# A change to a kernel

A Trainium2 kernel in raw Bass. Each change is traced through the code before it is run; then its result is given, and at the end why.

## The inputs

From the reference program:

~~~python
kernel_name = 'mk_adaln_ffn_d2_seqx_r4_05a06f'
~~~

The reference program's inputs, by name, type and shape:

~~~text
x: float32 [16, 256, 512]
cond_2048: float32 [16, 512]
L0_cond_rms_weight: float32 [512]
L0_cond_Wk: float32 [512, 512]
L0_cond_Wo: float32 [512, 512]
L0_cond_ln_gamma: float32 [512]
L0_cond_ln_beta: float32 [512]
L0_ffn_w_gate: float32 [2048, 512]
L0_ffn_w_up: float32 [2048, 512]
L0_ffn_w_down: float32 [512, 2048]
L1_cond_W_ih: float32 [512, 1536]
L1_cond_W_hh: float32 [512, 1536]
L1_cond_b_ih: float32 [1536]
L1_cond_b_hh: float32 [1536]
L1_ffn_W: float32 [512, 512]
L1_ffn_bias: float32 [512]
L1_ffn_rw1: float32 [64, 512]
L1_ffn_rb1: float32 [64]
L1_ffn_rw2: float32 [32, 64]
L1_ffn_rb2: float32 [32]
L1_ffn_A: float32 [16, 16, 512]
L1_ffn_B: float32 [16, 512, 16]
L1_ffn_gates: float32 [16]
~~~

## The kernel

This version passes the check below. Parts that the changes do not touch are left out, as marked.

~~~python
from contextlib import ExitStack
import concourse.bass as bass
from concourse import mybir
F32 = mybir.dt.float32
BF16 = mybir.dt.bfloat16
F16 = mybir.dt.float16
F8 = mybir.dt.float8e4
U32 = mybir.dt.uint32
U16 = mybir.dt.uint16
U8 = mybir.dt.uint8
ALU = mybir.AluOpType
ACT = mybir.ActivationFunctionType
AX_X = mybir.AxisListType.X
P = 128
B, T, D = 16, 256, 512
STEPS = P // B
TILES = T // STEPS
KD = D // P
FF = 2048
NF = FF // D
MXB = 32
GATES = 3 * D
HB = KD * B
GATE_R, GATE_Z, GATE_N = range(3)
EXPERTS, RANK, HID = 16, 16, 64
XA = EXPERTS * RANK
ROUTE = XA + HID
BLOCKS = P // B
XRING = 8
SUM_PARTS = 10
ATTENTION = 10
FIRST_HOP = SUM_PARTS - 1
FIRST_SLOT = FIRST_HOP + ATTENTION
PIECE = 1024
PIECES = 3 * FF * D // P // PIECE
EXP_MASK = 0x7F800000
EXP_MASK_HIGH = 0x7F80
TO_F8 = 2.0 ** -5
SHRUNK = 2.0 ** 4
W_GREW = 2.0
PART_PRODUCTS = ((0, 0), (0, 1), (1, 0))
TINY = 2.0 ** -120
ROUND_SLOPE = 80.0
ROUND_LEAST = 185.0
ROUND_UNIT = 2.0 ** 3
MOST_ROUND = (ROUND_UNIT * (255 + ROUND_LEAST)) ** 2
W_CLIP = 3.0
FILL_UPS = 10
AHEAD = 2
SCALED = 2.0 ** 13
LEAST = 2.0 ** -40
FILLS = 7
def count(tile, per_tile, more=0):
    if tile < 0:
        return 0
    if tile >= TILES:
        return TILES * per_tile
    return tile * per_tile + more
def wait(engine, sem, value):
    if value > 0:
        engine.wait_ge(sem, value)
def blocked(ap):
    return ap.rearrange("p (n k) -> p n k", k=MXB)
def spread(ap):
    return ap.unsqueeze(2).broadcast_to([P, ap.shape[1], MXB])
def build(nc, x_steps, h0, ident, pick, block_mask, iota, rms_w, query, WkT, WoT, gamma, beta,
          ffn_w, W_ih, W_hh, b_ih, b_hh, WL, bias, rb1, rw2T, rb2, gates, BT, x1_dram, out):
    with ExitStack() as ctx:
        def sb(name, shape, dt=F32):
            return ctx.enter_context(nc.sbuf_tensor(name, shape, dt))
        def sem(name):
            return ctx.enter_context(nc.semaphore(name))
        def bank(name):
            return ctx.enter_context(nc.psum_tensor(name, [P, 512], F32))
        ps_wide = ctx.enter_context(nc.psum_tensor("ps_rn_turn", [P, 1024], F32))
# ... lines 76 to 92 left out
        S_W, S_H, S_WH, S_INV = (scale[:, i:i + 1] for i in range(4))
        scale_half = sb("scale_half", [P, 4])
        HALF_S_H, HALF_S_INV = scale_half[:, 1:2], scale_half[:, 3:4]
        scale_l = sb("scale_l", [P, 4])
        S_I, S_L, L_INV, S_WH_BY_I = (scale_l[:, i:i + 1] for i in range(4))
        scale_x = sb("scale_x", [P, 2])
        S_X, X_TO_WH = (scale_x[:, i:i + 1] for i in range(2))
        idf, idb = sb("idf", [P, P]), sb("idb", [P, P], BF16)
        iota_b = sb("iota_b", [P, EXPERTS])
        rb1_b, rb2_b, gates_b = sb("rb1_b", [P, HID]), sb("rb2_b", [P, EXPERTS]), sb("gates_b", [P, EXPERTS])
        rw2_sb = sb("rw2_sb", [HID, EXPERTS])
        minus_half = sb("minus_half", [P, 1])
        xin, xs, xn, xg = sb("xin", [P, D]), sb("xs", [P, D]), sb("xn", [P, D]), sb("xg", [P, D])
        stats, mv, ve, rstd = sb("stats", [P, 6]), sb("mv", [P, 2]), sb("ve", [P, 1]), sb("rstd", [P, 1])
        qam, qe, qe16, qinv = (sb(n, [P, D // MXB]) for n in ("qam", "qe", "qe16", "qinv"))
        q8, q8c = sb("q8", [P, D], F8), sb("q8c", [P, D], BF16)
        qx = sb("qx", [P, D], BF16)
        qxT = [sb(f"qxT{u}", [P, KD, P], BF16) for u in range(2)]
        sg_gs = sb("sg_gs", [P, 2 * D])
        gs, inter = [sg_gs[:, u * D:(u + 1) * D] for u in range(2)], sb("inter", [P, D])
        fam, fe, fe16, finv = (sb(n, [P, D // MXB]) for n in ("fam", "fe", "fe16", "finv"))
        f8, f8c = sb("f8", [P, D], F8), sb("f8c", [P, D], BF16)
        qf = sb("qf", [P, D], BF16)
        qfT = sb("qfT", [P, NF * KD, P], BF16)
        xres, x1 = sb("xres", [P, D]), sb("x1", [P, D])
        x1T = sb("x1T", [P, 2, KD, P], F16)
        row_max = sb("row_max", [P, 1])
        x_max, x_clamped, x_inverse = (sb(x, [1, 1]) for x in ("x_max", "x_clamped", "x_inverse"))
        x_row, ones_b = sb("x_row", [1, 2], BF16), sb("ones_b", [1, P], BF16)
        row_power = sb("row_power", [P, 1], BF16)
        gi = sb("gi", [P, 2 * 3 * STEPS * HB])
        h = sb("h", [P, HB])
        hx_first = sb("hx_first", [P, 2 * KD, B], F16)
        r_half, r_pre, z_half, z_pre = (sb(x, [P, HB]) for x in ("r_half", "r_pre", "z_half", "z_pre"))
        hn_half, hn, r_tanh, z_tanh = (sb(x, [P, HB]) for x in ("hn_half", "hn", "r_tanh", "z_tanh"))
        rn, n_pre, n, less_z, zh, zn = (sb(x, [P, HB]) for x in ("rn", "n_pre", "n", "less_z", "zh", "zn"))
        hT = [sb(f"hT{u}", [P, 2 * KD, P], F16) for u in range(2)]
        x1_in_bias, y = sb("x1_in_bias", [P, 2 * D]), sb("y", [P, D])
        x1_in, x1_bias = x1_in_bias[:, 0:D], x1_in_bias[:, D:2 * D]
        xa = sb("xa", [P, ROUTE])
        hid_pre, hid = sb("hid_pre", [P, HID]), sb("hid", [P, HID])
        hidT = sb("hidT", [HID, P])
        lg0, lg = sb("lg0", [P, EXPERTS]), sb("lg", [P, EXPERTS])
        top, top_at, at_f = sb("top", [P, 8]), sb("top_at", [P, 8], U32), sb("at_f", [P, 8])
        gap, gap_tanh, share = sb("gap", [P, 1]), sb("gap_tanh", [P, 1]), sb("share", [P, 2])
        c0, c1, coeff = (sb(x, [P, EXPERTS]) for x in ("c0", "c1", "coeff"))
        wxa = sb("wxa", [P, XA])
        wxaT = sb("wxaT", [P, XA // P, P])
        wst = [stage[:, 0:PIECE], sg_gs[:, 0:PIECE]]
        wih_staged = [x[:, u * GATES:(u + 1) * GATES] for x in (gi, stage) for u in range(2)]
        qfT_flat = qfT[:, :, :].rearrange("p k n -> p (k n)")
        wy = [gi[:, u * PIECE:(u + 1) * PIECE] for u in range(3)]
        w_abs = [stage[:, PIECE + u * PIECE // 4:PIECE + (u + 1) * PIECE // 4].bitcast(U8) for u in range(2)]
        w_round, round_least = ps_wide[:, :], sb("round_least", [P, 1])
        wqn = [qfT_flat[:, u * PIECE:(u + 1) * PIECE] for u in range(2)]
        wam, w_least = ps_gi[:, 0:MXB], ps_gi[:, MXB:2 * MXB]
        winv = [sb(f"winv{u}", [P, PIECE // MXB]) for u in range(2)]
        wsc = [sb(f"wsc{u}", [P, PIECE // MXB]) for u in range(4)]
        wih_flat = wih[:, 0:KD, :].rearrange("p k n -> p (k n)")
        whh_flat = whh[:, :, :, :].rearrange("p k u n -> p (k u n)").bitcast(F32)
        xtile = [wih_flat[:, u * D:(u + 1) * D] for u in range(XRING)]
        wk_sb = wih_flat[:, XRING * D:XRING * D + KD * D].rearrange("p (k n) -> p k n", k=KD)
        wo_sb = whh_flat[:, 0:KD * D].rearrange("p (k n) -> p k n", k=KD)
        br, brT, keys, qw, rw_b, q_b = (whh_flat[:, KD * D + i * D:KD * D + (i + 1) * D] for i in range(6))
        pick_sb = inter
        sq, kq = xs, xn
        attT = xg
        maskA, A = sb("maskA", [P, P]), sb("A", [P, P])
        ssq, dot, ms, rinv, score = (sb(x, [P, 1]) for x in ("ssq", "dot", "ms", "rinv", "score"))
        row = [sb(f"row{u}", [1, P])[:, :] for u in range(3)]
        rowm, rows_, rowr = sb("rowm", [1, B]), sb("rows_", [1, B]), sb("rowr", [1, B])
        acol = sb("acol", [P, 1])
        row_sums, most = sb("row_sums", [P, 3, KD]), sb("most", [P, 2])
        unused = x1_in_bias[:, :].bitcast(BF16)
        most_all, least, power, inverse = (sb(x, [1, 2]) for x in ("most_all", "least", "power", "inverse"))
        scale_row, scale_row_l, ones_row = sb("scale_row", [1, 4]), sb("scale_row_l", [1, 4]), sb("ones_row", [1, P])
        least_l, product = sb("least_l", [1, 2]), sb("product", [1, 2])
        first_consts, consts = sem("first_consts_loaded"), sem("consts_loaded")
        CONSTS, att_consts = 13, sem("attention_consts_loaded")
        xt_loaded = [sem(f"xtile_loaded{u}") for u in range(XRING)]
        wkwo_loaded, whh_loaded, wih_loaded, wl_loaded, bt_loaded = (
            sem(x) for x in ("wk_wo_loaded", "whh_loaded", "wih_loaded", "wl_loaded", "bt_loaded"))
        h0_loaded, filled = sem("h0_loaded"), sem("filled")
        most_dve, most_mm, scale_mm, scale_kept = (
            sem(x) for x in ("scale_steps", "maxima_in_rows", "scale_spread", "scale_kept"))
        whh_hi, whh_lo, wih_hi, wih_lo, wl_hi, wl_lo = (
            sem(x) for x in ("whh_high_part", "whh_low_part", "wih_high_part", "wih_low_part", "wl_high_part",
                             "wl_low_part"))
        x_small, x_row_ok, x_row_mm, x_scale_mm, x_scale_ok, x_hi = (
            sem(x) for x in ("x1_scale_steps", "x1_row_ready", "x1_maxima_in_row", "x1_scale_spread", "x1_scale_ready",
                             "x1T_high_part"))
        summed, summed_w = sem("tile_in_block_sums"), sem("weight_row_sums")
        at_pe, at_act, at_dve, at_pool = sem("att_pe"), sem("att_act"), sem("att_dve"), sem("att_pool")
        w_loaded = [sem(f"w_piece_loaded{u}") for u in range(2)]
        w_small, w_y, w_abs_ok = sem("w_scales"), sem("w_scaled"), sem("w_absolute")
        w_round_ok, w_added = sem("w_rounding_ready"), sem("w_rounding_added")
        w_q, w_out, w_mm, w_ev = sem("w_rounded"), sem("w_quantised"), sem("w_turned"), sem("w_kept")
        c_dve = sem("consts_computed")
        xin_loaded, xs_done, q_stat, ve_done, rstd_done = (
            sem(x) for x in ("xin_loaded", "xs_done", "q_stats", "q_var_eps", "q_rstd"))
        xn_done, xg_done, xb_done = sem("q_normed"), sem("q_times_gamma"), sem("q_plus_beta")
        q_small, q8_done, q8c_done, qx_done = sem("q_scales"), sem("q8_done"), sem("q8_clipped"), sem("qx_done")
        qx_turned = [sem(f"qx_turned{u}") for u in range(2)]
        gate_mm, up_mm, gs_done, inter_done = (
            sem(x) for x in ("gate_mm", "up_mm", "gate_silu", "inter_done"))
        f_small, f8_done, f8c_done, qf_done = sem("f_scales"), sem("f8_done"), sem("f8_clipped"), sem("qf_done")
        qf_turned, d_mm = [sem(f"qf_turned{n}") for n in range(NF)], sem("down_mm")
        xres_loaded, x1_done, x1_stored, x_mm, x_ev = (
            sem(x) for x in ("xres_loaded", "x1_done", "x1_stored", "x1_turned", "x1T_ready"))
        gi_mm, gi_ev = sem("gi_mm"), sem("gi_ready")
        rn_mm, z_mm, r_half_ok, z_half_ok, hn_half_ok, r_pre_ok, z_pre_ok, hn_ok = (
            sem(x) for x in ("rn_mm", "z_mm", "r_half", "z_half", "hn_half", "r_pre_ready", "z_pre_ready", "hn_ready"))
        r_ok, z_ok, rn_ok, n_pre_ok, n_ok, zh_ok, zn_ok, h_ok, hx_hi, hx_ok = (
            sem(x) for x in ("r_ready", "z_ready", "rn_ready", "n_pre_ready", "n_ready", "z_times_h_ready",
                             "z_less_one_times_n_ready", "h_ready", "h_high_part", "h_parts_ready"))
        x1in_loaded, x1b_done = sem("x1_in_loaded"), sem("x1_bias_ready")
        la_mm, xa_ok, hp_ok, hid_ok, hidT_mm, hidT_ok, lg_mm = (
            sem(x) for x in ("route_mm", "xa_ready", "hid_pre_ready", "hid_ready",
                             "hid_turned", "hidT_ready", "logits_mm"))
        l_small, gap_ok, share_ok, coeff_ok, wxa_ok, wxa_mm, wxaT_ok = (
            sem(x) for x in ("logit_steps", "gap_tanh_ready", "shares_ready", "coeff_ready", "wxa_ready",
                             "wxa_turned", "wxaT_ready"))
        base_mm, y_mm, y_ok, y_stored = sem("base_mm"), sem("y_mm"), sem("y_ready"), sem("y_stored")
        block = ctx.enter_context(nc.Block())
        def beside_piece(p):
            if p < PIECES - 1:
                return range(max(p - FIRST_SLOT, 0), max(p - FIRST_SLOT + 1, 0))
            return range(p - FIRST_SLOT, STEPS)
        def sums_upto(p):
            return 0 if p < 0 else min(TILES, XRING + p * (TILES - XRING) // (SUM_PARTS - 1))
        def over_tiles(slot):
            for c in range(-3, TILES + 1):
                for s in range(STEPS):
                    slot(c, s)
        TURNS = PIECES // 2
        def count_piece(turn, u, more=0):
            return turn * 2 + (u + more)
        def up_bank(i):
            return ps_z if i < FILL_UPS else ps_up
        def gi_gate(c, gate):
            at = (c % 2 * 3 + gate) * D
            part = gi[:, at:at + D]
            return part.rearrange("p (k n) -> p k n", k=KD)
        def hx(t):
            if t < 0:
                return hx_first[:, :, :]
            c, s = t // STEPS, t % STEPS
            return hT[c % 2][:, :, s * B:(s + 1) * B]
        def h_part(t, u):
            return hx(t)[:, u::2, :]
        def nothing(step):
            pass
        def stages(c):
            return tuple(0 <= c + d < TILES for d in (4, 3, 2, 1))
        def recurrent(c, s):
            r, b = divmod(c * STEPS + s + AHEAD, STEPS)
            return r, b, 0 <= r < TILES, 0 <= r - 1 < TILES
        @block.sync
        def _(sp):
            def piece(turn, u):
                wait(sp, w_y, count_piece(turn, u, -1))
                at = (turn * 2 + u) * P
                sp.dma_start(wst[u][:, :], ffn_w[at:at + P, :]).then_inc(w_loaded[u], 16)
            small = [(rw_b, rms_w.partition_broadcast(P)), (q_b, query.partition_broadcast(P)),
                     (maskA[:, :], block_mask), (iota_b[:, :], iota.partition_broadcast(P)),
                     (gamma_b[:, :], gamma.partition_broadcast(P)), (beta_b[:, :], beta.partition_broadcast(P)),
                     (bias_b[:, :], bias.partition_broadcast(P)), (b_i[:, :], b_ih), (b_h[:, :], b_hh),
                     (rb1_b[:, :], rb1.partition_broadcast(P)), (rb2_b[:, :], rb2[0:EXPERTS].partition_broadcast(P)),
                     (gates_b[:, :], gates.partition_broadcast(P)), (rw2_sb[:, :], rw2T)]
            assert len(small) == CONSTS
            def x_upto(p):
                return sums_upto(p - 1)
            def beside(p):
                for t in range(x_upto(p - 1), x_upto(p)):
                    wait(sp, summed, t - XRING + 1)
                    sp.dma_start(xtile[t % XRING], x_steps[t * P:(t + 1) * P, :]).then_inc(xt_loaded[t % XRING], 16)
                if p in (7, 8):
                    for dst, src in small[(p - 7) * 2:(p - 6) * 2]:
                        sp.dma_start(dst, src).then_inc(att_consts, 16)
                if 14 <= p < 19:
                    for dst, src in small[(p - 12) * 2:(p - 11) * 2]:
                        sp.dma_start(dst, src).then_inc(consts, 16)
                if p == SUM_PARTS + 1:
                    sp.dma_start(wk_sb, WkT).then_inc(wkwo_loaded, 16)
                if p == SUM_PARTS + 3:
                    sp.dma_start(wo_sb, WoT).then_inc(wkwo_loaded, 16)
                    sp.dma_start(h[:, :], h0).then_inc(h0_loaded, 16)
                    load_x_in(0)
                k = p - FIRST_HOP - 7
                if 0 <= k < KD:
                    sp.wait_ge(at_pe, 2)
                    sp.dma_start(wih[:, k, :], W_hh[:, k, :]).then_inc(whh_loaded, 16)
                for s in beside_piece(p):
                    slot(-4, s)
            def load_x1(l):
                wait(sp, x1b_done, count(l, 1))
                sp.wait_ge(x1_stored, count(l, 1, 1) * 16)
                sp.dma_start(x1_in[:, :], rows(x1_dram, l)).then_inc(x1in_loaded, 16)
            def store_y(l):
                sp.wait_ge(y_ok, count(l, 1, 1))
                sp.dma_start(rows(out, l), y[:, :]).then_inc(y_stored, 16)
            def loads(c):
                Q, F, E, I = stages(c)
                if E:
                    wait(sp, x1_done, count(c + 2, 1))
                    sp.dma_start(xres[:, :], rows(x_steps, c + 2)).then_inc(xres_loaded, 16)
            def load_x_in(q):
                wait(sp, xs_done, count(q, 1))
                sp.dma_start(xin[:, :], rows(x_steps, q)).then_inc(xin_loaded, 16)
            def stores(c):
                Q, F, E, I = stages(c)
                if E:
                    sp.wait_ge(x1_done, count(c + 2, 1, 1))
                    sp.dma_start(rows(x1_dram, c + 2), x1[:, :]).then_inc(x1_stored, 16)
            def rows(dram, t):
                return dram[t * P:(t + 1) * P, :]
            def turn_qx(q):
                sp.wait_ge(qx_done, count(q, 1, 1))
                wait(sp, up_mm, count(q - 1, NF))
                sp.dma_start_transpose(qxT[q % 2][:, :, :], qx[:, :]).then_inc(qx_turned[q % 2], 16)
            def turn_inter(f, n):
                sp.wait_ge(qf_done, count(f, NF, n + 1))
                wait(sp, d_mm, count(f - 1, NF, n + 1))
                sp.dma_start_transpose(qfT[:, n * KD:(n + 1) * KD, :], qf[:, :]).then_inc(qf_turned[n], 16)
            def turns(c, s):
                Q, F, E, I = stages(c)
                if E and s == 1:
                    turn_inter(c + 2, NF - 1)
                if Q and s == 7:
                    turn_qx(c + 4)
                if F and s in (3, 5, 7):
                    turn_inter(c + 3, s // 2 - 1)
# ... lines 325 to 352 left out
        def _(act):
            first = [(idf[:, :], ident), (pick_sb[:, 0:pick.shape[1]], pick)]
            for dst, src in first:
                act.dma_start(dst, src).then_inc(first_consts, 16)
            def keep_piece(turn, u):
                ps = (ps_up, ps_z)[u]
                act.wait_ge(w_mm, count_piece(turn, u, 1))
                nc.scalar.activation(wq[:, turn * 2 + u:turn * 2 + u + 1, :], ps[:, :].bitcast(BF16).unsqueeze(1),
                                     ACT.Copy).then_inc(w_ev, 1)
            def absolute(p):
                act.wait_ge(w_y, p + 1)
                wait(act, w_round_ok, p - 1)
                nc.scalar.activation(w_abs[p % 2], wy[p % 3], ACT.Abs, scale=ROUND_SLOPE).then_inc(w_abs_ok, 1)
            def summand(p):
                act.wait_ge(w_abs_ok, p + 1)
                wait(act, w_q, p)
                if p == 0:
                    act.wait_ge(filled, FILLS)
                nc.scalar.activation(w_round, w_abs[p % 2], ACT.Square, bias=round_least[:, 0:1],
                                     scale=ROUND_UNIT).then_inc(w_round_ok, 1)
            def piece(turn, u):
                p = count_piece(turn, u)
                if p == 0:
                    absolute(0)
                    summand(0)
                    absolute(1)
                if p > 0:
                    keep_piece((p - 1) // 2, (p - 1) % 2)
                if p + 2 < PIECES:
                    absolute(p + 2)
                if p + 1 < PIECES:
                    summand(p + 1)
                if p == PIECES - 1:
                    keep_piece(turn, u)
            def attention(step):
                if step == 0:
# ... lines 389 to 408 left out
            def absolute_sums(which, k, w):
                wait(act, summed_w, which * KD + k)
                nc.scalar.activation(unused[:, 0:w.shape[1]], w, ACT.Abs,
                                     accum_out=row_sums[:, which, k:k + 1]).then_inc(summed_w, 1)
            def weights(c, s):
# ... lines 414 to 421 left out
                if c in (-3, -2) and s == 2:
                    act.wait_ge(scale_mm, c + 4)
                    if c == -3:
                        nc.scalar.activation(scale_half[:, :], ps_route[:, 0:4], ACT.Copy, scale=0.5)
                    nc.scalar.activation((scale if c == -3 else scale_l)[:, :], ps_route[:, 0:4],
                                         ACT.Copy).then_inc(scale_kept, 1)
                if c == -3 and 3 <= s < 3 + KD:
# ... lines 429 to 463 left out
                                         ACT.Copy).then_inc(wxaT_ok, 1)
                if E and s == 7:
                    act.wait_ge(x_scale_mm, count(e, 1, 1))
                    wait(act, x_ev, count(e, 1))
                    wait(act, gi_ev, count(e, 3))
                    nc.scalar.activation(scale_x[:, :], ps_x_scale, ACT.Copy).then_inc(x_scale_ok, 1)
                    act.wait_ge(x_mm, count(e, 1, 1))
                    wait(act, gi_mm, count(e, 3))
                    act.wait_ge(x_scale_ok, count(e, 1, 1))
                    nc.scalar.activation(x1T[:, 0, :, :], ps_turn[:, :].rearrange("p (k n) -> p k n", k=KD),
                                         ACT.Copy, scale=S_X).then_inc(x_hi, 1)
                if I and s in (1, 2, 4):
                    g = s // 2
                    act.wait_ge(gi_mm, count(i, 3, g + 1))
                    if c == -1:
                        act.wait_ge(c_dve, 4)
                    for k in range(KD):
                        last = nc.scalar.activation(gi_gate(i, g)[:, k, :], ps_gi[:, k * P:(k + 1) * P], ACT.Identity,
                                                    bias=b_i[:, g * KD + k:g * KD + k + 1], scale=X_TO_WH)
                    last.then_inc(gi_ev, 1)
            def slot(c, s):
                Q, F, E, I = stages(c)
                r, b, R, L = recurrent(c, s)
                if R:
                    t1 = r * STEPS + (b + 1)
                    act.wait_ge(r_pre_ok, t1)
                    nc.scalar.activation(r_tanh[:, :], r_pre[:, :], ACT.Tanh, scale=HALF_S_INV).then_inc(r_ok, 1)
                    act.wait_ge(z_pre_ok, t1)
                    nc.scalar.activation(z_tanh[:, :], z_pre[:, :], ACT.Tanh, scale=HALF_S_INV).then_inc(z_ok, 1)
                    act.wait_ge(n_pre_ok, t1)
                    nc.scalar.activation(n[:, :], n_pre[:, :], ACT.Tanh, scale=HALF_S_INV).then_inc(n_ok, 1)
                if c == 0:
                    weights(c, s)
                others(c, s, Q, F, E, I, r, b, L)
                if c in (-3, -2):
                    weights(c, s)
            for p in range(PIECES):
                piece(p // 2, p % 2)
                attention(p - FIRST_HOP)
                k = p - PIECES + KD + 1
                if 0 <= k < KD:
                    act.wait_ge(whh_loaded, 16 * KD)
                    absolute_sums(0, k, wih[:, k, :])
            over_tiles(slot)
        @block.vector
        def _(dve):
            v = nc.vector
            def scales(turn, u):
                k = count_piece(turn, u) * 4
                dve.wait_ge(w_loaded[u], (turn + 1) * 16)
                v.tensor_reduce(wam, blocked(wst[u][:, :]), AX_X, ALU.max,
                                apply_absolute_value=True).then_inc(w_small, 1)
                dve.wait_ge(w_small, k + 1)
                v.tensor_scalar(w_least, wam, TINY, None, ALU.max).then_inc(w_small, 1)
                dve.wait_ge(w_small, k + 2)
                v.tensor_scalar(winv[u][:, :].bitcast(U32), w_least.bitcast(U32), EXP_MASK, EXP_MASK,
                                ALU.bitwise_and, ALU.bitwise_xor).then_inc(w_small, 1)
                wait(dve, w_out, count_piece(turn, u, -3))
                v.tensor_scalar(wsc[count_piece(turn, u) % 4][:, :].bitcast(U32), w_least.bitcast(U32), EXP_MASK, None,
                                ALU.bitwise_and).then_inc(w_small, 1)
            def piece(turn, u):
                p = count_piece(turn, u)
                dve.wait_ge(w_round_ok, p + 1)
                v.scalar_tensor_tensor(wy[p % 3], wy[p % 3], -W_CLIP, w_round, ALU.max, ALU.add).then_inc(w_added, 1)
                dve.wait_ge(w_added, p + 1)
                v.scalar_tensor_tensor(wy[p % 3], wy[p % 3], MOST_ROUND + W_CLIP, w_round, ALU.min, ALU.subtract)\
                    .then_inc(w_q, 1)
                if p + 3 < PIECES:
                    scales((p + 3) // 2, (p + 3) % 2)
            def attention(step):
                if step == 0:
                    dve.wait_ge(att_consts, 64)
                    v.tensor_tensor(qw, rw_b, q_b, ALU.mult).then_inc(at_dve, 1)
                if step == 3:
                    dve.wait_ge(at_act, 3)
                    dve.wait_ge(at_dve, 1)
                    v.tensor_tensor(sq[:, :], keys, keys, ALU.mult).then_inc(at_dve, 1)
                    v.tensor_tensor(kq[:, :], keys, qw, ALU.mult).then_inc(at_dve, 1)
                    dve.wait_ge(at_dve, 2)
                    v.reduce_sum(ssq[:, :], sq[:, :], AX_X).then_inc(at_dve, 1)
                    dve.wait_ge(at_dve, 3)
                    v.reduce_sum(dot[:, :], kq[:, :], AX_X).then_inc(at_dve, 1)
                if step == 4:
                    dve.wait_ge(at_pool, 2)
                    dve.wait_ge(at_dve, 5)
                    v.tensor_tensor(score[:, :], dot[:, :], rinv[:, :], ALU.mult).then_inc(at_dve, 1)
                if step == 5:
                    scores = ps_base[0:1, 0:P]
                    dve.wait_ge(at_pe, 3)
                    v.reduce_max(rowm[:, :], scores.rearrange("p (n b) -> p b n", b=B), AX_X).then_inc(at_dve, 1)
                    dve.wait_ge(at_dve, 7)
                    v.tensor_tensor(row[0].rearrange("p (n b) -> p n b", b=B), scores.rearrange("p (n b) -> p n b", b=B),
                                    rowm[:, :].unsqueeze(1).broadcast_to([1, BLOCKS, B]), ALU.subtract)\
                        .then_inc(at_dve, 1)
                if step == 6:
                    dve.wait_ge(at_act, 4)
                    v.reduce_sum(rows_[:, :], row[1].rearrange("p (n b) -> p b n", b=B), AX_X).then_inc(at_dve, 1)
                    dve.wait_ge(at_dve, 9)
                    v.reciprocal(rowr[:, :], rows_[:, :]).then_inc(at_dve, 1)
                    dve.wait_ge(at_dve, 10)
                    v.tensor_tensor(row[2].rearrange("p (n b) -> p n b", b=B), row[1].rearrange("p (n b) -> p n b", b=B),
                                    rowr[:, :].unsqueeze(1).broadcast_to([1, BLOCKS, B]), ALU.mult).then_inc(at_dve, 1)
                if step == 7:
                    dve.wait_ge(at_act, 5)
                    v.tensor_scalar(A[:, :], maskA[:, :], acol[:, 0:1], None, ALU.mult).then_inc(at_dve, 1)
            def scales_in_row(s, at, floor, out):
                v.reduce_max(most_all[:, :], ps_route[0:1, 0:2 * P].rearrange("p (n k) -> p n k", k=P),
                             AX_X).then_inc(most_dve, 1)
                dve.wait_ge(most_dve, at + 1)
                v.tensor_scalar(power[:, :].bitcast(U32), most_all[:, :].bitcast(U32), EXP_MASK, None,
                                ALU.bitwise_and).then_inc(most_dve, 1)
                dve.wait_ge(most_dve, at + 2)
                dve.wait_ge(filled, FILLS)
                v.tensor_tensor(power[:, :], power[:, :], floor[:, :], ALU.max).then_inc(most_dve, 1)
                dve.wait_ge(most_dve, at + 3)
                v.reciprocal(inverse[:, :], power[:, :]).then_inc(most_dve, 1)
# ... lines 580 to 582 left out
            def input_weights(c, s):
                at = 9
                if (c, s) == (-2, 0):
                    dve.wait_ge(most_mm, 1)
                    dve.wait_ge(summed_w, 3 * KD)
                    for i in range(2):
                        v.reduce_max(most[:, i:i + 1], row_sums[:, i + 1, :], AX_X).then_inc(most_dve, 1)
                if (c, s) == (-2, 1):
                    dve.wait_ge(most_mm, 2)
# ... lines 592 to 611 left out
            def gru_weights(s):
                if s == 0:
                    dve.wait_ge(summed_w, KD)
                    v.reduce_max(most[:, 0:1], row_sums[:, 0, :], AX_X).then_inc(most_dve, 1)
                    dve.wait_ge(h0_loaded, 16)
                    v.tensor_reduce(most[:, 1:2], h[:, :], AX_X, ALU.max,
                                    apply_absolute_value=True).then_inc(most_dve, 1)
                if s == 1:
# ... lines 620 to 641 left out
            def by_chunk(ap):
                return ap.rearrange("p (k b) -> p k b", k=KD)
            def low_part(t):
                dve.wait_ge(h_ok, t + 2)
                v.tensor_tensor(h_part(t, 1), by_chunk(h[:, :]), h_part(t, 0), ALU.subtract).then_inc(hx_ok, 1)
            def gi_step(c, gate, s):
                return gi_gate(c, gate)[:, :, s * B:(s + 1) * B]
# ... lines 649 to 693 left out
            def mx_max(small, src, am):
                v.tensor_reduce(am[:, :], blocked(src[:, :]), AX_X, ALU.max,
                                apply_absolute_value=True).then_inc(small, 1)
            def mx_scales(small, k, am, am_least, power, inverse, used, used_n):
                dve.wait_ge(small, k + 1)
                v.tensor_scalar(am_least[:, :], am[:, :], TINY, None, ALU.max).then_inc(small, 1)
                dve.wait_ge(small, k + 2)
                v.tensor_scalar(inverse[:, :].bitcast(U32), am_least[:, :].bitcast(U32), EXP_MASK, EXP_MASK,
                                ALU.bitwise_and, ALU.bitwise_xor).then_inc(small, 1)
                wait(dve, used, used_n)
                v.tensor_scalar(power[:, :].bitcast(U32), am_least[:, :].bitcast(U32), EXP_MASK, None,
                                ALU.bitwise_and).then_inc(small, 1)
            def to_f8(small, k, out8, src, inverse, done):
                dve.wait_ge(small, k + 3)
                v.scalar_tensor_tensor(blocked(out8[:, :]), blocked(src[:, :]), TO_F8, spread(inverse[:, :]), ALU.mult,
                                       ALU.mult, saturate=False).then_inc(done, 1)
            def clip(out, in8, ready, at, used, done):
                wait(dve, used, at)
                dve.wait_ge(ready, at + 1)
                v.tensor_scalar(out[:, :], in8[:, :], 7.5 / 64, -7.5 / 64, ALU.min, ALU.max).then_inc(done, 1)
            def ffn(c, s, place, F, E):
                f, e = c + 3, c + 2
                t, n, there = (f, (s - 2) // 2, F) if s >= 2 else (e, NF - 1, E)
                if s % 2 == 1:
                    t, n, there = (f, (s - 3) // 2, F) if s >= 3 else (e, NF - 1, E)
                at = count(t, NF, n)
                if s % 2 == 0 and there:
# ... lines 721 to 733 left out
            def others(c, s, place, Q, F, E, I, r, b, L):
# ... lines 735 to 747 left out
                if L and there == (4, 2):
                    dve.wait_ge(l_small, count(l, 6, 2))
                    v.max(top[:, :], lg[:, :]).then_inc(l_small, 1)
                if L and there == (5, 1):
                    dve.wait_ge(l_small, count(l, 6, 3))
# ... lines 753 to 771 left out
                if E and here == (5, 0):
                    dve.wait_ge(x1_done, count(e, 1, 1))
                    wait(dve, x_small, count(e, 6))
                    v.tensor_reduce(row_max[:, :], x1[:, :], AX_X, ALU.max, apply_absolute_value=True)\
                        .then_inc(x_small, 1)
                    dve.wait_ge(x_small, count(e, 6, 1))
                    v.tensor_scalar(row_power[:, :].bitcast(U16), row_max[:, :].bitcast(U16)[:, 1:2], EXP_MASK_HIGH, None,
                                    ALU.bitwise_and).then_inc(x_small, 1)
                if E and here == (6, 0):
                    dve.wait_ge(x_row_mm, count(e, 1, 1))
                    v.reduce_max(x_max[:, :], ps_x_row, AX_X).then_inc(x_small, 1)
                if E and here == (6, 2):
                    dve.wait_ge(x_small, count(e, 6, 3))
                    v.tensor_scalar(x_clamped[:, :], x_max[:, :], LEAST, None, ALU.max).then_inc(x_small, 1)
                if E and here == (7, 0):
                    dve.wait_ge(x_small, count(e, 6, 4))
# ... lines 788 to 824 left out
            def slot(c, s):
                Q, F, E, I = stages(c)
                r, b, R, L = recurrent(c, s)
                def beside(place):
                    others(c, s, place, Q, F, E, I, r, b, L)
                beside(0)
                if R:
                    recur(r, b, beside)
                else:
                    beside(1)
                    beside(2)
                if c == -3:
                    gru_weights(s)
                if c in (-2, 0):
                    input_weights(c, s)
                beside(3)
            scales(0, 0)
            dve.wait_ge(first_consts, 32)
            v.tensor_copy(idb[:, :], idf[:, :]).then_inc(c_dve, 1)
            scales(0, 1)
            scales(1, 0)
            for p in range(PIECES):
                for s in beside_piece(p):
                    slot(-4, s)
                piece(p // 2, p % 2)
                attention(p - FIRST_HOP)
            over_tiles(slot)
        @block.gpsimd
        def _(pool):
            g = nc.gpsimd
            g.memset(minus_half[:, :], -0.5).then_inc(filled, 1)
            g.memset(least_l[:, :], LEAST).then_inc(filled, 1)
            g.memset(ones_row[:, :], 1.0).then_inc(filled, 1)
            g.memset(ones_b[:, :], 1.0).then_inc(filled, 1)
            g.memset(round_least[:, :], ROUND_UNIT * ROUND_LEAST).then_inc(filled, 1)
            g.memset(least[:, 0:1], LEAST).then_inc(filled, 1)
            g.memset(least[:, 1:2], 1.0).then_inc(filled, 1)
            def attention(step):
                if step != 4:
                    return
                pool.wait_ge(at_dve, 4)
                g.tensor_scalar(ms[:, :], ssq[:, :], 1.0 / D, 1e-6, ALU.mult, ALU.add).then_inc(at_pool, 1)
                pool.wait_ge(at_pool, 1)
                pool.wait_ge(filled, 1)
                g.tensor_tensor(rinv[:, :], ms[:, :], minus_half[:, :], ALU.pow).then_inc(at_pool, 1)
            def add_proj(q):
                pool.wait_ge(xin_loaded, count(q, 16, 16))
                wait(pool, xn_done, count(q, 1))
                if q == 0:
                    pool.wait_ge(at_act, 7)
                g.tensor_tensor(xs[:, :], xin[:, :], proj[:, :], ALU.add).then_inc(xs_done, 1)
            def scale_piece(turn, u):
                p = count_piece(turn, u)
                wait(pool, w_out, p - 2)
                pool.wait_ge(w_small, (p + 1) * 4)
                g.tensor_tensor(blocked(wy[p % 3]), blocked(wst[u][:, :]), spread(winv[u][:, :]),
                                ALU.mult).then_inc(w_y, 1)
            def piece(turn, u):
                p = count_piece(turn, u)
                if p + 2 < PIECES:
                    scale_piece(turn + 1, u)
                attention(p - FIRST_HOP)
                for s in beside_piece(p):
                    slot(-4, s)
                if p == PIECES - 1:
                    add_proj(1)
                pool.wait_ge(w_q, count_piece(turn, u, 1))
                wait(pool, w_mm, count_piece(turn, u, -1))
                g.tensor_tensor(blocked(wqn[u]), blocked(wy[p % 3]), spread(wsc[p % 4][:, :]),
                                ALU.mult).then_inc(w_out, 1)
            def slot(c, s):
                Q, F, E, I = stages(c)
                r, b, R, L = recurrent(c, s)
                q, f, e, l = c + 4, c + 3, c + 2, r - 1
                if Q and s == 0 and q != 1:
                    add_proj(q)
                if s % 2 == 1:
                    t, n, there = (f, (s - 3) // 2, F) if s >= 3 else (e, NF - 1, E)
                    if there:
                        at = count(t, NF, n)
                        pool.wait_ge(f8c_done, at + 1)
                        wait(pool, qf_turned[(at - 1) % NF], (at + NF - 1) // NF * 16)
                        g.tensor_tensor(blocked(qf[:, :]), blocked(f8c[:, :]), spread(fe16[:, :]),
                                        ALU.mult).then_inc(qf_done, 1)
                if Q and s == 1:
                    pool.wait_ge(q_stat, count(q, 2, 2))
                    g.tensor_scalar(ve[:, :], mv[:, 1:2], 1e-6, None, ALU.add).then_inc(ve_done, 1)
                    pool.wait_ge(ve_done, count(q, 1, 1))
                    g.tensor_tensor(rstd[:, :], ve[:, :], minus_half[:, :], ALU.pow).then_inc(rstd_done, 1)
                if Q and s == 2:
                    pool.wait_ge(xn_done, count(q, 1, 1))
                    wait(pool, q8_done, count(q, 1))
                    if q == 0:
                        pool.wait_ge(consts, 16 * (CONSTS - 4))
                    g.tensor_tensor(xg[:, :], xn[:, :], gamma_b[:, :], ALU.mult).then_inc(xg_done, 1)
                    pool.wait_ge(xg_done, count(q, 1, 1))
                    g.tensor_tensor(xg[:, :], xg[:, :], beta_b[:, :], ALU.add).then_inc(xb_done, 1)
                if L and b == 3:
                    pool.wait_ge(x1in_loaded, count(l, 16, 16))
                    wait(pool, y_ok, count(l, 1))
                    g.tensor_tensor(x1_bias[:, :], x1_in[:, :], bias_b[:, :], ALU.add).then_inc(x1b_done, 1)
                if L and b == 5:
                    pool.wait_ge(gap_ok, count(l, 1, 1))
                    for place, sign in enumerate((0.5, -0.5)):
                        g.tensor_scalar(share[:, place:place + 1], gap_tanh[:, :], sign, 0.5, ALU.mult,
# ... lines 930 to 937 left out
                if Q and s == 6:
                    pool.wait_ge(q8c_done, count(q, 1, 1))
                    wait(pool, qx_turned[(q - 1) % 2], (q + 1) // 2 * 16)
                    g.tensor_tensor(blocked(qx[:, :]), blocked(q8c[:, :]), spread(qe16[:, :]),
                                    ALU.mult).then_inc(qx_done, 1)
            scale_piece(0, 0)
# ... lines 944 to 948 left out
        def _(pe):
            mm, turn_ = nc.tensor.matmul, nc.tensor.transpose
            def block_sums(p):
                if p == 0:
                    pe.wait_ge(first_consts, 32)
                for t in range(sums_upto(p - 1), sums_upto(p)):
                    pe.wait_ge(xt_loaded[t % XRING], 16 * (t // XRING + 1))
                    first = (BLOCKS - 1 - t * BLOCKS // TILES) * B
                    mm(ps_down[:, :], pick_sb[:, first:first + P], xtile[t % XRING], start=t == 0,
                       stop=t == TILES - 1).then_inc(summed, 1)
            def piece(turn, u):
                ps = (ps_up, ps_z)[u]
                wait(pe, w_ev, count_piece(turn, u, -1))
                pe.wait_ge(w_out, count_piece(turn, u, 1))
                for m in range(PIECE // P):
                    last = turn_(ps[:, :].bitcast(BF16)[:, m * P:(m + 1) * P], wqn[u][:, m * P:(m + 1) * P], idb[:, :])
                last.then_inc(w_mm, 1)
# ... lines 966 to 996 left out
            def w_ffn(base, n, k):
                return wq[:, base + 2 * n:base + 2 * n + 2, k * 256:(k + 1) * 256]
            def w_down(i):
                return wq[:, 16 + i // 8:24:2, (i % 8) * P:(i % 8 + 1) * P]
            def gate(f, n):
                if n == 0:
                    pe.wait_ge(qx_turned[f % 2], (f // 2 + 1) * 16)
                i = count(f, NF, n)
                wait(pe, gs_done, i)
                if i > FILL_UPS:
                    pe.wait_ge(inter_done, i)
                for k in range(KD):
                    last = mm(ps_gate[:, :], qxT[f % 2][:, k, :], w_ffn(0, n, k), start=k == 0, stop=k == KD - 1)
                last.then_inc(gate_mm, 1)
            def up(f, n):
                i = count(f, NF, n)
                if i < FILL_UPS:
                    wait(pe, inter_done, i)
                else:
                    pe.wait_ge(gs_done, i + 1)
                for k in range(KD):
                    last = mm(up_bank(i)[:, :], qxT[f % 2][:, k, :], w_ffn(8, n, k), start=k == 0, stop=k == KD - 1)
                last.then_inc(up_mm, 1)
            def down(f, n):
                pe.wait_ge(qf_turned[n], (f + 1) * 16)
                if n == 0:
                    wait(pe, x1_done, count(f, 1))
                for k in range(KD):
                    i = n * KD + k
                    last = mm(ps_down[:, :], qfT[:, i, :], w_down(i), start=i == 0, stop=i == NF * KD - 1)
                last.then_inc(d_mm, 1)
            def max_row(e, L):
                pe.wait_ge(x_small, count(e, 6, 2))
                wait(pe, x_scale_ok, count(e, 1))
                if L:
                    pe.wait_ge(wxaT_ok, count(e - 3, 1, 1))
                mm(ps_x_row, row_power[:, :], idb[:, :], start=True, stop=True).then_inc(x_row_mm, 1)
            def spread_scale(e, L):
                pe.wait_ge(x_small, count(e, 6, 6))
                pe.wait_ge(x_row_ok, count(e, 1, 1))
                if L:
                    pe.wait_ge(xa_ok, count(e - 2, 1, 1))
                mm(ps_x_scale, ones_b[:, :], x_row[:, :], start=True, stop=True).then_inc(x_scale_mm, 1)
            def turn_x1(e):
                pe.wait_ge(x1_done, count(e, 1, 1))
                wait(pe, x_ev, count(e, 1))
                for k in range(KD):
                    last = turn_(ps_turn[:, k * P:(k + 1) * P], x1[:, k * P:(k + 1) * P], idf[:, :])
                last.then_inc(x_mm, 1)
            def x_wih(i, n, js):
                if js[0] == 0:
                    pe.wait_ge(x_ev, count(i, 1, 1))
                    wait(pe, gi_ev, count(i, 3, n))
                for j in js:
                    for k in range(KD):
                        for w, x in PART_PRODUCTS:
                            at = w * GATES + n * D + j * P
                            last = mm(ps_gi[:, j * P:(j + 1) * P], wih_parts[:, k, at:at + P], x1T[:, x, k, :],
                                      start=k + w + x == 0, stop=k == KD - 1 and w == 1)
                if js[-1] == KD - 1:
                    last.then_inc(gi_mm, 1)
            def state_by_weights(l, out, k, at, n, stop):
                for w, x in PART_PRODUCTS:
                    begin = w * (D + ROUTE) + at
                    last = mm(out, hT[l % 2][:, 2 * k + x, :], wl_parts[:, k, begin:begin + n], start=k + w + x == 0,
                              stop=stop and w == 1)
                return last
            def route(l, ks):
                if ks[0] == 0:
                    pe.wait_ge(hx_ok, (l + 1) * STEPS + 1)
                    wait(pe, wxaT_ok, count(l, 1))
                    wait(pe, x_small, count(l + 2, 6, 3))
                for k in ks:
                    last = state_by_weights(l, ps_route[:, 0:ROUTE], k, D, ROUTE, stop=k == KD - 1)
                if ks[-1] == KD - 1:
                    last.then_inc(la_mm, 1)
            def turn_hid(l):
                pe.wait_ge(hid_ok, count(l, 1, 1))
                pe.wait_ge(xa_ok, count(l, 1, 1))
                pe.wait_ge(x_scale_ok, count(l + 2, 1, 1))
                turn_(ps_h1T, hid[:, :], idf[:, :]).then_inc(hidT_mm, 1)
            def logits(l):
                pe.wait_ge(hidT_ok, count(l, 1, 1))
                mm(ps_logit, hidT[:, :], rw2_sb[:, :], start=True, stop=True).then_inc(lg_mm, 1)
            def turn_wxa(l):
                pe.wait_ge(wxa_ok, count(l, 1, 1))
                for m in range(XA // P):
                    last = turn_(ps_route[:, m * P:(m + 1) * P], wxa[:, m * P:(m + 1) * P], idf[:, :])
                last.then_inc(wxa_mm, 1)
            def base(l, k):
                if k == 0:
                    pe.wait_ge(hx_ok, (l + 1) * STEPS + 1)
                    wait(pe, y_ok, count(l, 1))
                last = state_by_weights(l, ps_base[:, :], k, 0, D, stop=False)
                if k == KD - 1:
                    last.then_inc(base_mm, 1)
            def experts(l, m):
                if m == 0:
                    pe.wait_ge(wxaT_ok, count(l, 1, 1))
                last = mm(ps_base[:, :], wxaT[:, m, :], bt[:, m, :], start=False, stop=m == XA // P - 1)
                if m == XA // P - 1:
                    last.then_inc(y_mm, 1)
# ... lines 1099 to 1101 left out
            def others(c, s, Q, F, E, I, r, b, R, L):
# ... lines 1103 to 1127 left out
                if L:
                    for k in (base_parts if R else base_parts_at_end).get(b, ()):
                        base(l, k)
            def state_products(t, ps, at, gate):
                for j in range(KD):
                    for k in range(KD):
                        for u in range(2):
                            last = mm(ps[:, (at + j) * 2 * B:(at + j + 1) * 2 * B],
                                      whh[:, k, u, gate * D + j * P:gate * D + (j + 1) * P],
                                      hx(t)[:, 2 * k:2 * k + 2, :], start=k + u == 0,
                                      stop=k + u == KD)
                return last
            def weights_scales(c, s):
                at = 0 if c == -3 else 9
                if s == 0:
                    pe.wait_ge(most_dve, at + 2)
# ... lines 1144 to 1148 left out
                if s == 1:
                    pe.wait_ge(filled, FILLS)
                    pe.wait_ge(most_dve, 9 if c == -3 else 20)
                    mm(ps_route[:, 0:4], ones_row[:, :], (scale_row if c == -3 else scale_row_l)[:, :], start=True,
                       stop=True).then_inc(scale_mm, 1)
            def slot(c, s):
                Q, F, E, I = stages(c)
# ... lines 1156 to 1182 left out
def kernel(x, cond_2048, L0_cond_rms_weight, L0_cond_Wk, L0_cond_Wo, L0_cond_ln_gamma, L0_cond_ln_beta,
# ... lines 1184 to 1189 left out
    def arr(a):
        return np.asarray(a)
    def chunks(w):
        w = arr(w)
        return w.reshape(w.shape[0] // P, P, w.shape[1]).transpose(1, 0, 2)
    def on_partitions(w):
        return arr(w).reshape(-1, P).T
# ... lines 1197 to 1204 left out
    ins = dict(
# ... lines 1206 to 1209 left out
        WkT=chunks(arr(L0_cond_Wk).T), WoT=chunks(arr(L0_cond_Wo).T),
        gamma=arr(L0_cond_ln_gamma), beta=arr(L0_cond_ln_beta), ffn_w=ffn,
        W_ih=chunks(L1_cond_W_ih), W_hh=chunks(L1_cond_W_hh),
        b_ih=on_partitions(L1_cond_b_ih), b_hh=on_partitions(L1_cond_b_hh),
        WL=chunks(np.concatenate([arr(L1_ffn_W), arr(L1_ffn_A).reshape(XA, D), arr(L1_ffn_rw1)]).T),
# ... lines 1215 to 1218 left out
    for name, a in ins.items():
        a = np.ascontiguousarray(a)
        arrays[f"in_{name}"] = a
        args[name] = nc.dram_tensor(f"in_{name}", a.shape, mybir.dt.from_np(a.dtype), kind="ExternalInput").ap()
    x1_dram = nc.dram_tensor("x1_dram", (T * B, D), F32, kind="Internal").ap()
    out = nc.dram_tensor("out_rows", (T * B, D), F32, kind="ExternalOutput").ap()
# ... lines 1225 to 1228 left out
~~~

## The check

Each version is built for the chip and then run in the instruction-level simulator with its race detector on. The run must end, and the outputs must be finite and agree with the reference within bounds. A version can fail by a data race, a semaphore race, a deadlock, NaN or inf, wrong values, a read of memory that it has not written, or a refusal by the build. The simulator fills memory that was never written with NaN and refuses most reads of bytes that still belong to an earlier tile. The race detector takes semaphore waits and drains, with what follows from them, as order. Queue order serves between TensorE's matmuls and transposes, except in the row-tile case below; on another engine it does not order a compute instruction's write after an earlier compute instruction's read, whatever the distance. It also counts as data races, when nothing orders them, two engines on one PSUM bank and 32-partition quadrant, reads included; two matmuls from different row tiles of one tiling mode into one bank and quadrant; and two Pool instructions in which different Q7 cores both read or both write the same 16 partitions, the cores being counted from each operand's start partition. A wait on an engine's compute instruction covers its earlier compute instructions. Most reads of SBUF or PSUM bytes last written under another tensor's name are refused, padding included.

## Change 1, to the kernel above

~~~diff
--- before.py
+++ after.py
@@ -142,6 +142,7 @@
         wih_staged = [x[:, u * GATES:(u + 1) * GATES] for x in (gi, stage) for u in range(2)]
         qfT_flat = qfT[:, :, :].rearrange("p k n -> p (k n)")
         wy = [gi[:, u * PIECE:(u + 1) * PIECE] for u in range(3)]
+        wst_third = x1_in_bias[:, :]
         w_abs = [stage[:, PIECE + u * PIECE // 4:PIECE + (u + 1) * PIECE // 4].bitcast(U8) for u in range(2)]
         w_round, round_least = ps_wide[:, :], sb("round_least", [P, 1])
         wqn = [qfT_flat[:, u * PIECE:(u + 1) * PIECE] for u in range(2)]
@@ -184,6 +185,7 @@
         summed, summed_w = sem("tile_in_block_sums"), sem("weight_row_sums")
         at_pe, at_act, at_dve, at_pool = sem("att_pe"), sem("att_act"), sem("att_dve"), sem("att_pool")
         w_loaded = [sem(f"w_piece_loaded{u}") for u in range(2)]
+        w_third_loaded = sem("w_third_piece_loaded")
         w_small, w_y, w_abs_ok = sem("w_scales"), sem("w_scaled"), sem("w_absolute")
         w_round_ok, w_added = sem("w_rounding_ready"), sem("w_rounding_added")
         w_q, w_out, w_mm, w_ev = sem("w_rounded"), sem("w_quantised"), sem("w_turned"), sem("w_kept")
@@ -227,6 +229,12 @@
         TURNS = PIECES // 2
         def count_piece(turn, u, more=0):
             return turn * 2 + (u + more)
+        def staged(p):
+            return wst_third if p == 2 else wst[p % 2]
+        def piece_loaded(p):
+            if p == 2:
+                return w_third_loaded, 16
+            return w_loaded[p % 2], (p // 2 + (1 if p < 2 or p % 2 else 0)) * 16
         def up_bank(i):
             return ps_z if i < FILL_UPS else ps_up
         def gi_gate(c, gate):
@@ -250,9 +258,10 @@
         @block.sync
         def _(sp):
             def piece(turn, u):
-                wait(sp, w_y, count_piece(turn, u, -1))
-                at = (turn * 2 + u) * P
-                sp.dma_start(wst[u][:, :], ffn_w[at:at + P, :]).then_inc(w_loaded[u], 16)
+                p = count_piece(turn, u)
+                if p > 2:
+                    sp.wait_ge(w_y, p - 1)
+                sp.dma_start(staged(p), ffn_w[p * P:(p + 1) * P, :]).then_inc(piece_loaded(p)[0], 16)
             small = [(rw_b, rms_w.partition_broadcast(P)), (q_b, query.partition_broadcast(P)),
                      (maskA[:, :], block_mask), (iota_b[:, :], iota.partition_broadcast(P)),
                      (gamma_b[:, :], gamma.partition_broadcast(P)), (beta_b[:, :], beta.partition_broadcast(P)),
@@ -261,7 +270,7 @@
                      (gates_b[:, :], gates.partition_broadcast(P)), (rw2_sb[:, :], rw2T)]
             assert len(small) == CONSTS
             def x_upto(p):
-                return sums_upto(p - 1)
+                return sums_upto(p - 1) if p > 1 else 0
             def beside(p):
                 for t in range(x_upto(p - 1), x_upto(p)):
                     wait(sp, summed, t - XRING + 1)
@@ -510,8 +519,8 @@
             v = nc.vector
             def scales(turn, u):
                 k = count_piece(turn, u) * 4
-                dve.wait_ge(w_loaded[u], (turn + 1) * 16)
-                v.tensor_reduce(wam, blocked(wst[u][:, :]), AX_X, ALU.max,
+                dve.wait_ge(*piece_loaded(k // 4))
+                v.tensor_reduce(wam, blocked(staged(k // 4)), AX_X, ALU.max,
                                 apply_absolute_value=True).then_inc(w_small, 1)
                 dve.wait_ge(w_small, k + 1)
                 v.tensor_scalar(w_least, wam, TINY, None, ALU.max).then_inc(w_small, 1)
@@ -877,7 +886,7 @@
                 p = count_piece(turn, u)
                 wait(pool, w_out, p - 2)
                 pool.wait_ge(w_small, (p + 1) * 4)
-                g.tensor_tensor(blocked(wy[p % 3]), blocked(wst[u][:, :]), spread(winv[u][:, :]),
+                g.tensor_tensor(blocked(wy[p % 3]), blocked(staged(p)), spread(winv[u][:, :]),
                                 ALU.mult).then_inc(w_y, 1)
             def piece(turn, u):
                 p = count_piece(turn, u)
~~~

### Trace

1. The diff, hunk by hunk.
 - `wst_third = x1_in_bias[:, :]`: a third staging view, [128, 1024] F32.
 - New semaphore `w_third_loaded`.
 - `staged(p)` picks the buffer. `piece_loaded(p)` picks the semaphore and its value.
 - SP `piece`: piece 2 goes to the third buffer, and the `w_y` wait remains only for p > 2.
 - `x_upto`: tiles 0..7 move from `beside(1)` to `beside(2)`.
 - DVE `scales`: wait and input follow the helpers.
 - Pool `scale_piece`: input follows `staged(p)`, and `winv[u]` keeps two slots.

2. Shape and legality. `x1_in_bias` is `[P, 2 * D]` = 1024 F32 columns and PIECE is 1024, so one piece fits exactly. `blocked` gives 32 blocks of 32. It is SBUF, legal for the DMA, DVE and Pool. No space is added.

3. Semaphore values. PIECES = 3·2048·512/128/1024 = 24.
 - p=0: `w_loaded[0]`, 16. p=1: `w_loaded[1]`, 16. p=2: third, 16.
 - p=3: `w_loaded[1]`, (1+1)·16 = 32, its second load.
 - p=4: `w_loaded[0]`, (2+0)·16 = 32, its second load, since piece 2 left that stream.
 - p=5: 48, third load after 1 and 3. p=6: 48, third after 0 and 4.
 - p=22: 11·16 = 176; even loads 0, 4, ..., 22 number 11. p=23: 12·16 = 192; odd loads number 12.
 The values match the loads.

4. Could two loads in flight share a semaphore? Load 3 waits `w_y` ≥ 2. Pool's `w_y` for piece 1 follows `w_small` ≥ 8, which follows DVE's wait for load 1. Load 4 waits `w_y` ≥ 3, after piece 0 was consumed. Each count is complete before the next load on that semaphore starts, so the partial-count hazard that the Trainium skill describes in "DMA: Bandwidth & Descriptors" does not arise.

5. Staging buffers. Load 3 overwrites `wst[1]`, whose readers are the DVE reduce and the Pool multiply of piece 1; `sp.wait_ge(w_y, 2)` follows both. Load 4 overwrites `wst[0]` last read for piece 0, covered by 3. Piece 2 has a fresh buffer, so it needs no wait for the staging bytes themselves.

6. Other users of `x1_in_bias`. `unused` is written by ACT in `absolute_sums`, with k = p − 19, hence from p = 19. By then ACT has passed `w_y` waits far above 3, and `w_y` = 3 says that Pool's read of the third buffer is over; the DVE reduce came before it through `w_small` ≥ 12. `load_x1` waits for `x1_stored`, much later. All these names are views of one tensor. This buffer is clear in the printed lines.

7. Tile loads. Formerly `x_upto(1)` = `sums_upto(0)` = 8; now it is 0. `x_upto(2)` = `sums_upto(1)` = 8 + 24//9 = 10 both ways. So `beside(2)` now issues tiles 0..9. Tile 8 waits `summed` ≥ 1, tile 9 waits ≥ 2. Can that wait block for ever? Tiles 0 and 1 are issued on the same queue before it, and SP has then issued the same weight pieces and tiles as formerly when it reached tile 8. PE's first sum needs no later load than before. Ring slots 0 and 1 are reused only after their matmul. `x_upto(3)` onward is unchanged.

8. The removed wait. Formerly SP held piece 2 with `wait(sp, w_y, 1)`: 2 − 1 = 1. What else rested on that wait? `scales(1, 0)` is piece 2 with u = 0, and it writes `winv[0]`, the slot that piece 0 used:
 `v.tensor_scalar(winv[u][:, :].bitcast(U32), w_least.bitcast(U32), EXP_MASK, EXP_MASK, ...)`.
 The reader of the earlier contents is Pool's `scale_piece(0, 0)`:
 `g.tensor_tensor(blocked(wy[p % 3]), blocked(staged(p)), spread(winv[u][:, :]), ALU.mult).then_inc(w_y, 1)`.
 Formerly the chain was: Pool reads `winv[0]`, `w_y` = 1, SP issues load 2, `w_loaded[0]` = 32, DVE writes `winv[0]`.

9. The chain now, for DVE:
 - `scales(0, 0)`: waits load 0, then writes `winv[0]`; after its fourth operation `w_small` = 4.
 - `dve.wait_ge(first_consts, 32)` and the `idb` copy: these wait on DMAs issued by ACT only.
 - `scales(0, 1)`: waits `w_loaded[1]` ≥ 16 and writes `winv[1]`; `w_small` = 8.
 - `scales(1, 0)`: waits `w_third_loaded` ≥ 16, reduces; waits `w_small` ≥ 9; `w_least`; waits `w_small` ≥ 10; writes `winv[0]`.
 The `wait(dve, w_out, count_piece(turn, u, -3))` stands after that write and its value is −1, so it issues nothing.

10. Does any of these waits include Pool's first multiply? `w_small` is raised by DVE alone. Load 2 in SP follows loads 0 and 1, neither of which waits, and `beside(0)` and `beside(1)` issue nothing in the printed lines: the tile ranges are empty, `beside_piece` is empty below p = 19, and the constant loads begin at p = 7. SP's main loop stands in left-out lines; no printed line gives it a wait on `w_y` before piece 2. Pool, for its part, waits only `w_small` ≥ 4 before reading `winv[0]`. Hence its read has no order against DVE's second write. The DVE/GpSimd shared port is not an ordering: the Trainium skill ("Trainium Architecture — The Big Picture") says that engines run in parallel and synchronise only through semaphores.

11. Could `winv[1]` suffer alike? `scales(1, 1)` for piece 3 waits load 3, and that load waits `w_y` ≥ 2, which covers Pool's read for piece 1. Piece 4 has `w_y` ≥ 3. Later pieces keep p − 1. Only piece 2 lost its protection.

12. The remaining `wsc` and `wy` slots. `wsc` has four slots and pieces 0, 1, 2 write 0, 1, 2, all distinct. `wy` has three slots, and piece 3 waits `w_out` ≥ 1. `wam` and `w_least` belong to DVE alone, and successive uses are linked by `w_small`: piece 2's reduce follows load 2 but is not preceded by a wait for `w_small` = 8. That load formerly supplied only `w_y` ≥ 1, that is `w_small` ≥ 4. The reads of `w_least` by piece 1 precede the new `w_least` write, which waits `w_small` ≥ 9, so that pair is closed. `wam`'s last read in piece 1 gave `w_small` = 6, and the `winv` write had waited for it. Closed.

13. Weighing. Loads, counts, ring order and the borrowed buffer hold. The fault is the write-after-read on `winv[0]`: DVE for piece 2 against Pool for piece 0, unordered on every schedule, at the start of the kernel. If DVE wins, piece 0 would also be scaled with the wrong inverse, but the missing order is met first. The forecast is a data race.

Verdict before the run: it fails with a data race (chance of passing: 4 in 100).

### Result

The version failed with a data race.

~~~text
RaceCondition: Single-core race (core 0)
WRITE(winv0) without proper synchronization with prior op READ(winv0) which is Pool instruction #13, but this WRITE is only synchronized with Pool instructions through #4.
Prior Instruction I-15688 :  PL TensorTensor wait:S[w_scales]>=4 out=[dt.float32@gi_set:[[3072, 128], [1, 1024]]] in=[dt.float32@stage_set:[[3072, 128], [1, 1024]], dt.float32@winv0_set:[[32, 128], [1, 32], [0, 32]]] op=AluOpType.mult  update:S[w_scaled]++1
Current Instruction I-4282 : DVE TensorScalarPtr wait:S[w_scales]>=10 out=[dt.uint32@winv0_set:[[32, 128], [1, 32]]] in=[dt.uint32@ps_gi_set+32:[[512, 128], [1, 32]], 2139095040, 2139095040] op0=AluOpType.bitwise_and reverse0=False op1=AluOpType.bitwise_xor reverse1=False apply_transpose=False is_tensor_scalar_addr=False is_scalar_tensor_tensor=False is_tensor_tensor_scan=False negate_second_output=False  update:S[w_scales]++1
~~~

## Trying a fix

Steps 8 to 10 found this: I-4282, DVE's `winv[0]` write for piece 2 (`w_scales` >= 10), lacks order behind I-15688, Pool #13, piece 0's multiply (`w_scales` >= 4). DVE must wait for `w_y` >= 1 there; the early load into `wst_third` can stay.

~~~diff
--- before.py
+++ after.py
@@ -526,4 +526,5 @@
                 v.tensor_scalar(w_least, wam, TINY, None, ALU.max).then_inc(w_small, 1)
                 dve.wait_ge(w_small, k + 2)
+                wait(dve, w_y, count_piece(turn, u, -1))
                 v.tensor_scalar(winv[u][:, :].bitcast(U32), w_least.bitcast(U32), EXP_MASK, EXP_MASK,
                                 ALU.bitwise_and, ALU.bitwise_xor).then_inc(w_small, 1)
~~~

For piece 2 the new wait counts Pool's first multiply, which needs only `w_small` >= 4, already raised, so no cycle forms. Pieces 0 and 1 issue nothing; from piece 3 on, the load has already waited for the same count. No space is added. The remaining risk is a second fault hidden behind the first, in the left-out users of `x1_in_bias` or in the moved tile loads; a pass is likely. Chance of passing: 88 in 100.

The patched version passed the check.

The run confirms that the added wait orders the pair; the patched version was not run on a chip. It cures the fault. Load 2 still starts early, but DVE's inverse for piece 2 now waits for Pool's first multiply, so that overlap is given up. "DVE must wait for `w_y` >= 1 there" is too strong: a third `winv` slot, indexed like `wy[p % 3]`, would also separate them; that was not tried. From piece 3 on the wait adds no order.

## Why change 1 failed

The rule comes from the code and the Trainium skill ("Trainium Architecture — The Big Picture"): engines synchronise only through semaphores, and a count that DVE alone raises covers a Pool read only if DVE raised it after a wait that covers that read. In the passing kernel the protection was indirect, through SP's `wait(sp, w_y, count_piece(turn, u, -1))` before load 2. A chip is open to the same race, and piece 0 could be scaled with piece 2's inverses; how often is not run.

The trace in hindsight. The forecast was right, and by the true cause. Steps 8 to 10 hold and decide the case. Recounted: piece 22 waits 11·16 = 176, piece 23 waits 12·16 = 192, and `x_upto(2)` is 8 + 24//9 = 10. Step 10 relied in part on SP's main loop, which is left out; the message settles that doubt. The patched version's pass supports steps 3 to 7 for the simulator: load counts, tile order and the borrowed `x1_in_bias` hold there. Step 11's claim that only piece 2 lost protection agrees with the code, since load 3 still waits `w_y` ≥ 2.

To carry over. When an extra staging buffer lets a load skip its wait, list every other buffer whose reuse was ordered through that load, here the two-slot `winv`, and check that each new write is still ordered behind the last reader, by a direct wait or through a chain of waits.
